# A change to a kernel

A Trainium2 kernel in Tile for eight cores. Each change is traced through the code before it is run; then its result is given, and at the end why.

## The inputs

From the reference program:

~~~python
kernel_name = 'mk_seq_preln_d1_jaxref_r8_f4f777'
_drawn_inputs = setup_float32
def setup_float32(seed: int=0):
    np.random.seed(seed)
    _w = jnp.asarray
    def _L0_attn_setup():
        import jax, jax.numpy as jnp
        import numpy as np
        import math
        D = 128
        H = 16
        HEAD_D = D // H
        T = 256
        B = 4
        key = jax.random.key(0)
        k1, k2, k3 = jax.random.split(key, 3)
        x = jax.random.normal(k1, (B, T, D), dtype=jnp.float32)
        w_attn = jax.random.normal(k2, (D, D + 2 * HEAD_D), dtype=jnp.float32) * (1.0 / math.sqrt(D))
        w_proj = jax.random.normal(k3, (D, D), dtype=jnp.float32) * (1.0 / math.sqrt(D))
        return {'x': x, 'w_attn': w_attn, 'w_proj': w_proj}
    _L0_attn_in = _L0_attn_setup()
    def _L0_ffn_setup():
        import jax, jax.numpy as jnp
        import numpy as np
        DIM = 128
        HEADS = 8
        NUM_EXPERTS = 8192
        NUM_KEYS = 32
        DIM_KEY = 64
        TOPK = 16
        def _rmsnorm(v, g):
            scale = jnp.sqrt(jnp.asarray(v.shape[-1], v.dtype))
            n = jnp.maximum(jnp.linalg.norm(v, axis=-1, keepdims=True), 1e-12)
            return v / n * g * scale
        key = jax.random.key(0)
        ks = jax.random.split(key, 6)
        B, N = (2, 64)
        x = jax.random.normal(ks[0], (B, N, DIM), dtype=jnp.float32)
        gamma = jnp.ones((DIM,), dtype=jnp.float32)
        wq = jax.random.normal(ks[1], (2 * HEADS * DIM_KEY, DIM), dtype=jnp.float32) * 0.02
        keys = jax.random.normal(ks[2], (HEADS, NUM_KEYS, 2, DIM_KEY), dtype=jnp.float32) * 0.02
        table_down = jax.random.normal(ks[3], (NUM_EXPERTS, DIM), dtype=jnp.float32) * 0.02
        table_up = jax.random.normal(ks[4], (NUM_EXPERTS, DIM), dtype=jnp.float32) * 0.02
        return {'x': x, 'gamma': gamma, 'wq': wq, 'keys': keys, 'table_down': table_down, 'table_up': table_up}
    _L0_ffn_in = _L0_ffn_setup()
    _d = {'L0_attn_x': _L0_attn_in['x'], 'L0_attn_w_attn': _L0_attn_in['w_attn'], 'L0_attn_w_proj': _L0_attn_in['w_proj'], 'L0_ffn_gamma': _L0_ffn_in['gamma'], 'L0_ffn_wq': _L0_ffn_in['wq'], 'L0_ffn_keys': _L0_ffn_in['keys'], 'L0_ffn_table_down': _L0_ffn_in['table_down'], 'L0_ffn_table_up': _L0_ffn_in['table_up']}
    _x0 = _d['L0_attn_x']
    _d['L0_attn_x'] = jax.random.normal(jax.random.fold_in(jax.random.key(0), 1), (16, 256, 128), dtype=_x0.dtype)
    del _x0
    return _d
def setup_float32(seed=0):
    import zlib
    import numpy as np
    out = dict(_drawn_inputs(seed))
    spreads = {'L0_ffn_gamma': (1.0, 0.6)}
    factors = {'L0_ffn_wq': 8.0, 'L0_ffn_keys': 8.0, 'L0_ffn_table_down': 8.0, 'L0_ffn_table_up': 8.0}
    for name, (base, spread) in spreads.items():
        noise = np.random.default_rng([zlib.crc32(name.encode()), seed]).standard_normal(out[name].shape)
        drawn = base * np.exp(spread * noise) if base else spread * noise
        out[name] = jnp.asarray(drawn.astype(out[name].dtype))
    for name, factor in factors.items():
        out[name] = (out[name] * factor).astype(out[name].dtype)
    return out
def setup_inputs():
    return {k: jnp.asarray(v).astype(jnp.bfloat16) for k, v in setup_float32(0).items()}
~~~

## The kernel

This version passes the check below.

~~~python
import contextlib
import numpy as np
import ml_dtypes
import concourse.bass as bass
import concourse.tile as tile
from concourse import mybir
F32 = mybir.dt.float32
BF16 = mybir.dt.bfloat16
ALU = mybir.AluOpType
ACTF = mybir.ActivationFunctionType
AX = mybir.AxisListType
H = 16
FH = 8
NE = 1024
NEG = -1e30
SCALE = 1.0 / (8.0 ** 0.5)
SAFE = 60.0
STEEP = 2.0 ** 23
HALVES = (slice(0, 512), slice(512, 1024))
ACT_HEADS = ((0, 1, 2, 4, 6), (1, 4, 6), (2,), (7,))
ORDER = "E0 S2 A1 S2 E0 S3 A1 S3 A1 S3 A2 S3 A1 A2 E1 A2 A3 E1 A2 A3 E2 A3 E2 A3 E3 E3"
BRANCH = (mybir.EngineType.PE, mybir.EngineType.DVE, mybir.EngineType.Activation, mybir.EngineType.Pool)
def input_shard_spec():
    return {"L0_attn_x": (("core_a", "core_b", "hbm"), None, None)}
def _constants():
    ident = np.eye(128, dtype=np.float32)
    sel = np.zeros((128, 32, 32), np.float32)
    for r in range(128):
        p, k = (r // 32) % 2, r % 32
        if p == 0:
            sel[r, k, :] = 1.0
        else:
            sel[r, :, k] = 1.0
    mask_kq = np.where(np.arange(128)[:, None] > np.arange(128)[None, :], NEG, 0.0)
    rows = np.zeros((128, 9), np.float32)
    rows[np.arange(128), np.arange(128) // 16] = 1.0
    rows[8::16, 8] = 1.0
    return ident, sel.reshape(128, 1024), np.concatenate([np.zeros((128, 128)), mask_kq.T], axis=1), rows
def kernel(tc, ins, outs):
    nc = tc.nc
    x_in = ins["L0_attn_x"]
    w_attn = ins["L0_attn_w_attn"]
    w_proj = ins["L0_attn_w_proj"]
    gamma = ins["L0_ffn_gamma"]
    wq = ins["L0_ffn_wq"]
    keys = ins["L0_ffn_keys"]
    t_down = ins["L0_ffn_table_down"]
    t_up = ins["L0_ffn_table_up"]
    out = outs[0]
    bf = lambda a: np.ascontiguousarray(a).astype(ml_dtypes.bfloat16)
    ident_np, sel_np, mqk_np, rows_np = _constants()
    with tc.tile_pool(name="const", bufs=1) as cp, \
            tc.tile_pool(name="act", bufs=1) as ap, \
            tc.tile_pool(name="work", bufs=2) as wp, \
            tc.tile_pool(name="ps", bufs=1, space=bass.MemoryType.PSUM) as ps, \
            contextlib.ExitStack() as gather:
        const = lambda a, name: nc.inline_tensor(a, name=name)[:, :]
        x_sb = cp.tile([128, 4, 128], BF16, name="x_sb")
        nc.sync.dma_start(out=x_sb[:, 0:2], in_=x_in[0].rearrange("(n p) d -> p n d", p=128))
        wa = cp.tile([128, 144], BF16, name="wa")
        nc.scalar.dma_start(out=wa[:], in_=w_attn[:, :])
        nc.sync.dma_start(out=x_sb[:, 2:4], in_=x_in[1].rearrange("(n p) d -> p n d", p=128))
        gam = cp.tile([128, 1], BF16, name="gam")
        nc.scalar.dma_start(out=gam[:], in_=gamma.rearrange("(d o) -> d o", o=1))
        ident = cp.tile([128, 128], BF16, name="ident")
        nc.sync.dma_start(out=ident[:], in_=const(bf(ident_np), "c_ident"))
        rows = cp.tile([128, 9], F32, name="rows")
        nc.scalar.dma_start(out=rows[:], in_=const(rows_np, "c_rows"))
        key_sb = cp.tile([128, 2, 128], BF16, name="key_sb")
        nc.sync.dma_start(out=key_sb[:], in_=keys.rearrange("(a h) k p d -> (h k) a (p d)", a=2))
        wq_sb = cp.tile([128, 8, 128], BF16, name="wq_sb")
        wq_v = wq.rearrange("(p h d) e -> p d h e", p=2, h=8)
        nc.sync.dma_start(out=wq_sb[0:64], in_=wq_v[0])
        nc.sync.dma_start(out=wq_sb[64:128], in_=wq_v[1])
        wpj = cp.tile([128, 128], BF16, name="wpj")
        nc.sync.dma_start(out=wpj[:], in_=w_proj[:, :])
        identf = cp.tile([128, 128], F32, name="identf")
        nc.sync.dma_start(out=identf[:], in_=const(ident_np, "c_identf"))
        sel = cp.tile([128, 1024], BF16, name="sel")
        nc.sync.dma_start(out=sel[:], in_=const(bf(sel_np), "c_sel"))
        nident = cp.tile([128, 128], BF16, name="nident")
        nc.sync.dma_start(out=nident[:], in_=const(bf(-ident_np), "c_nident"))
        wd_sb = cp.tile([128, 8, 128], BF16, name="wd_sb")
        nc.sync.dma_start(out=wd_sb[:], in_=t_down[0:NE, :].rearrange("(c p) d -> p c d", p=128))
        wu_sb = cp.tile([128, 8, 128], BF16, name="wu_sb")
        nc.sync.dma_start(out=wu_sb[:], in_=t_up[0:NE, :].rearrange("(c p) d -> p c d", p=128))
        mqk = cp.tile([128, 256], BF16, name="mqk")
        nc.sync.dma_start(out=mqk[:], in_=const(bf(mqk_np), "c_mqk"))
        mhalf = cp.tile([128, 4], F32, name="mhalf")
        nc.gpsimd.memset(mhalf[:], -0.5)
        one = cp.tile([128, 4], F32, name="one")
        nc.gpsimd.memset(one[:], 1.0)
        nc.gpsimd.tensor_tensor(out=one[:], in0=one[:], in1=mhalf[:], op=ALU.pow)
        wqa = cp.tile([128, 2, 4, 2, 16], BF16, name="wqa")
        nc.gpsimd.memset(wqa[:], 0.0)
        kpw = cp.tile([128, 2, 4, 2, 16], BF16, name="kpw")
        nc.gpsimd.memset(kpw[:], 0.0)
        nc.gpsimd.tensor_copy(out=wqa[:, :, :, :, 0:8].rearrange("p s g j d -> p (g j) s d"),
                              in_=wa[:, 0:128].rearrange("p (a s d) -> p a s d", s=2, d=8))
        for j in range(2):
            nc.gpsimd.tensor_copy(out=kpw[:, j, :, j, 0:8],
                                  in_=wa[:, 128:136].unsqueeze(1).broadcast_to([128, 4, 8]))
        gamf = cp.tile([128, 1], F32, name="gamf")
        va = ap.tile([128, 4, 9], BF16, name="va")
        nc.gpsimd.memset(va[:], 1.0)
        def stats(src, name):
            mv = ap.tile([128, 4, 2], F32, name="mv_" + name)
            st = ap.tile([128, 4, 6], F32, name="st_" + name)
            return st, mv
        st1, mv1 = stats(None, "a")
        rs1 = ap.tile([128, 4], F32, name="rs1")
        ln1 = ap.tile([128, 4, 128], BF16, name="ln1")
        lT = ap.tile([128, 512], BF16, name="lT")
        pt = lambda shape, dt, name: ps.tile(shape, dt, tag="big", offset=0, bufs=2, name=name)
        pm = lambda shape, dt, name: ps.tile(shape, dt, tag="m", offset=8192, bufs=2, name=name)
        pw = lambda shape, dt, name: ps.tile(shape, dt, tag="wt", offset=12288, bufs=1, name=name)
        pa = lambda shape, dt, name: ps.tile(shape, dt, tag="a", offset=12288, bufs=2, name=name)
        pd0 = lambda shape, dt, name: ps.tile(shape, dt, tag="d0", offset=0, bufs=2, name=name)
        pd = lambda shape, dt, name: ps.tile(shape, dt, tag="d", offset=0, bufs=3, name=name)
        qa = ap.tile([128, 2, 512], BF16, name="qa")
        kp = ap.tile([128, 2, 512], BF16, name="kp")
        qk = ap.tile([128, 2, 3], F32, name="qk")
        def project(b):
            for t in (2 * b, 2 * b + 1):
                nc.vector.bn_stats(out=st1[:, t, :], in_=x_sb[:, t, :])
                nc.vector.bn_aggr(out=mv1[:, t, :], in_=st1[:, t, :])
            rs = rs1[:, 2 * b:2 * b + 2]
            nc.vector.tensor_scalar(out=rs, in0=mv1[:, 2 * b:2 * b + 2, 1], scalar1=1e-5, scalar2=None, op0=ALU.add)
            nc.gpsimd.tensor_tensor(out=rs, in0=rs, in1=mhalf[:, 0:2], op=ALU.pow)
            lT_ps = pt([128, 256], BF16, "lT_ps")
            for t in (2 * b, 2 * b + 1):
                nc.vector.tensor_scalar(out=ln1[:, t, :], in0=x_sb[:, t, :], scalar1=mv1[:, t, 0:1],
                                        scalar2=rs1[:, t:t + 1], op0=ALU.subtract, op1=ALU.mult)
                nc.tensor.transpose(lT_ps[:, (t % 2) * 128:(t % 2) * 128 + 128], ln1[:, t, :], ident[:])
            c = slice(256 * b, 256 * b + 256)
            nc.scalar.copy(out=lT[:, c], in_=lT_ps[:])
            new = pa if b == 0 else pm
            q_ps, k_ps = new([128, 2, 256], F32, "q_ps")[:], new([128, 2, 256], F32, "k_ps")[:]
            for s in range(2):
                nc.tensor.matmul(q_ps[:, s, :], lhsT=wqa[:, s].rearrange("p a b c -> p (a b c)"), rhs=lT[:, c],
                                 start=True, stop=True)
            for j in range(2):
                nc.tensor.matmul(k_ps[:, j, :], lhsT=kpw[:, j].rearrange("p a b c -> p (a b c)"), rhs=lT[:, c],
                                 start=True, stop=True)
            nc.scalar.copy(out=qa[:, :, c], in_=q_ps)
            nc.vector.tensor_scalar(out=kp[:, :, c], in0=k_ps, scalar1=rows[:, 8:9], scalar2=None, op0=ALU.add)
            return q_ps, k_ps
        def bounds(b, q_ps, k_ps):
            nc.vector.tensor_reduce(out=qk[:, b, 0:2], in_=q_ps, axis=AX.X, op=ALU.max, apply_absolute_value=True)
            nc.vector.tensor_reduce(out=qk[:, b, 2:3], in_=k_ps.rearrange("p a b -> p (a b)"), axis=AX.X, op=ALU.max,
                                    apply_absolute_value=True)
        x1 = ap.tile([128, 4, 128], F32, name="x1")
        st2, mv2 = stats(None, "b")
        f2 = ap.tile([128, 4], F32, name="f2")
        xnT = ap.tile([128, 512], F32, name="xnT")
        xnTb = ap.tile([128, 512], BF16, name="xnTb")
        pT = [[ap.tile([128, H, 128], BF16, name="pT%d_%d" % (t, kt)) for kt in range(t % 2 + 1)] for t in range(4)]
        def scores_steps(t):
            b, qt = t // 2, t % 2
            q0 = t * 128
            for kt in range(qt + 1):
                k0 = (2 * b + kt) * 128
                p_t = pT[t][kt]
                for hh in range(2):
                    s_ps = pt([128, 2, 2, 2, 128], F32, "sT_ps")
                    for gl in range(2):
                        g = 2 * hh + gl
                        for j in range(2):
                            nc.tensor.matmul(s_ps[:, gl, j], lhsT=kp[32 * g:32 * g + 32, j, k0:k0 + 128],
                                             rhs=qa[32 * g:32 * g + 32, :, q0:q0 + 128],
                                             start=(j == 0), stop=(j == 1), skip_group_check=True)
                    nc.scalar.activation(out=p_t[:, hh * 8:hh * 8 + 8, :],
                                         in_=s_ps[:].rearrange("p g j s k -> p (g j s) k"), func=ACTF.Exp, scale=SCALE)
                    if kt == qt:
                        nc.gpsimd.affine_select(out=p_t[:, hh * 8:hh * 8 + 8, :], in_=p_t[:, hh * 8:hh * 8 + 8, :],
                                                pattern=[[0, 8], [1, 128]], compare_op=ALU.is_ge, fill=0.0,
                                                base=0, channel_multiplier=-1)
                    yield
        def scores(t):
            for _ in scores_steps(t):
                pass
        def attend_steps(t):
            b, qt = t // 2, t % 2
            q0 = t * 128
            y_ps = pa([128, H, 9], F32, "y_ps")
            for h in range(H):
                for kt in range(qt + 1):
                    nc.tensor.matmul(y_ps[:, h, :], lhsT=pT[t][kt][:, h, :], rhs=va[:, 2 * b + kt, :],
                                     start=(kt == 0), stop=(kt == qt))
            rden = wp.tile([128, H], F32, tag="rden", name="rden")
            nc.vector.reciprocal(out=rden[:], in_=y_ps[:, :, 8])
            y = wp.tile([128, H, 8], BF16, tag="y", name="y")
            nc.vector.tensor_tensor(out=y[:], in0=y_ps[:, :, 0:8],
                                    in1=rden[:].unsqueeze(2).broadcast_to([128, H, 8]), op=ALU.mult)
            yield
            yT_ps = pa([128, 128], BF16, "yT_ps")
            nc.tensor.transpose(yT_ps[:], y[:].rearrange("p a b -> p (a b)"), ident[:])
            yT = wp.tile([128, 128], BF16, tag="yT", name="yT")
            nc.vector.tensor_copy(out=yT[:], in_=yT_ps[:])
            yield
            pj_ps = pa([128, 128], F32, "pj_ps")
            nc.tensor.matmul(pj_ps[:], lhsT=yT[:], rhs=wpj[:], start=True, stop=True)
            nc.vector.tensor_tensor(out=x1[:, t, :], in0=pj_ps[:], in1=x_sb[:, t, :], op=ALU.add)
            nc.vector.bn_stats(out=st2[:, t, :], in_=x1[:, t, :])
            nc.vector.bn_aggr(out=mv2[:, t, :], in_=st2[:, t, :])
            tmp = wp.tile([128, 1], F32, tag="vtmp", name="vtmp")
            nc.vector.tensor_scalar(out=tmp[:], in0=mv2[:, t, 1:2], scalar1=1e-24 * 1e-5 / 128.0, scalar2=None,
                                    op0=ALU.max)
            nc.gpsimd.tensor_tensor(out=f2[:, t:t + 1], in0=tmp[:], in1=mhalf[:, 0:1], op=ALU.pow)
            xn = wp.tile([128, 128], F32, tag="xn", name="xn")
            nc.vector.tensor_scalar(out=xn[:], in0=x1[:, t, :], scalar1=mv2[:, t, 0:1],
                                    scalar2=f2[:, t:t + 1], op0=ALU.subtract, op1=ALU.mult)
            yield
            xT_ps = pa([128, 128], F32, "xT_ps")
            nc.tensor.transpose(xT_ps[:], xn[:], identf[:])
            nc.scalar.activation(out=xnT[:, q0:q0 + 128], in_=xT_ps[:], func=ACTF.Copy, scale=gamf[:, 0:1])
            nc.gpsimd.tensor_copy(out=xnTb[:, q0:q0 + 128], in_=xnT[:, q0:q0 + 128])
            yield
        def attend(t):
            for _ in attend_steps(t):
                pass
        gel = ap.tile([128, 8, 512], BF16, name="gel")
        hm = ap.tile([128, 2, 4, 512], BF16, name="hm")
        fin = ap.tile([128, 4, 128], BF16, name="fin")
        bc = lambda a, n: a.broadcast_to([128, 8, n])
        wdT = cp.tile([128, 1024], BF16, name="wdT")
        def prep_down():
            wdT_ps = pm([128, 1024], BF16, "wdT_ps")
            for c in range(8):
                nc.tensor.transpose(wdT_ps[:, c * 128:(c + 1) * 128], wd_sb[:, c, :], ident[:])
            nc.scalar.copy(out=wdT[:], in_=wdT_ps[:])
        def gelu_all():
            for c in range(0, 8, 2):
                h_ps = pd([128, 2, 512], F32, "h_ps")
                for i in range(2):
                    nc.tensor.matmul(h_ps[:, i, :], lhsT=wdT[:, (c + i) * 128:(c + i + 1) * 128], rhs=xnTb[:],
                                     start=True, stop=True)
                last = nc.scalar.activation(out=gel[:, c:c + 2, :], in_=h_ps[:], func=ACTF.Gelu)
            return last
        keep = [{} for _ in range(4)]
        def sims_steps(t):
            ts = slice(t * 128, t * 128 + 128)
            m_ps = pm([128, 4, 128], F32, "m_ps")
            for i in range(4):
                nc.tensor.matmul(m_ps[:, i, :], lhsT=wk[:, 2 * i:2 * i + 2].rearrange("p a b c -> p (a b c)"),
                                 rhs=xnT[:, ts], start=True, stop=True)
            hi = wp.tile([128, 4, 128], BF16, tag="hi", bufs=2, name="hi")
            nc.scalar.copy(out=hi[:], in_=m_ps[:])
            mid = wp.tile([128, 4, 128], BF16, tag="mid", bufs=2, name="mid")
            nc.vector.tensor_tensor(out=mid[:], in0=m_ps[:], in1=hi[:], op=ALU.subtract)
            yield
            s_ps = pm([128, 4, 128], F32, "sim_ps")
            for i in range(4):
                nc.tensor.matmul(s_ps[:, i, :], lhsT=hi[:, i, :], rhs=ident[:], start=True, stop=False)
                nc.tensor.matmul(s_ps[:, i, :], lhsT=mid[:, i, :], rhs=ident[:], start=False, stop=True)
            sm = wp.tile([128, 8, 2, 32], F32, tag="sm", bufs=4, name="sm")
            nc.scalar.copy(out=sm[:].rearrange("p h s k -> p (h s k)"), in_=s_ps[:].rearrange("p a b -> p (a b)"))
            for a in range(2):
                nc.sync.dma_start(out=hm[0:64, a, :, ts], in_=hi[64 * a:64 * a + 64])
                nc.sync.dma_start(out=hm[64:128, a, :, ts], in_=mid[64 * a:64 * a + 64])
            keep[t]["sm"] = sm
            yield
        def top_a(t):
            sm = keep[t]["sm"]
            t8 = wp.tile([128, 8, 2, 8], F32, tag="t8", bufs=4, name="t8")
            low = wp.tile([128, 8, 32], F32, tag="low", bufs=4, name="low")
            for h in range(FH):
                for p in range(2):
                    nc.vector.max(out=t8[:, h, p, :], in_=sm[:, h, p, :])
                nc.vector.match_replace(out=low[:, h, :], in_to_replace=t8[:, h, 1, :], in_values=sm[:, h, 1, :],
                                        imm_value=NEG)
            x8, y8 = t8[:, :, 0, :], t8[:, :, 1, :]
            nm = wp.tile([128, 8], F32, tag="nm", bufs=4, name="nm")
            nc.vector.scalar_tensor_tensor(out=nm[:], in0=x8[:, :, 0], scalar=-1.0, in1=y8[:, :, 0],
                                           op0=ALU.mult, op1=ALU.subtract)
            cd = wp.tile([128, 8, 93], F32, tag="cd", bufs=4, name="cd")
            wide = nc.vector if t == 0 else nc.gpsimd
            wide.tensor_tensor(out=cd[:, :, 0:32], in0=sm[:, :, 0, :], in1=bc(y8[:, :, 0:1], 32), op=ALU.add)
            wide.tensor_tensor(out=cd[:, :, 32:64], in0=low[:], in1=bc(x8[:, :, 0:1], 32), op=ALU.add)
            o = 64
            for a0, a1, b0, b1 in ((0, 2, 1, 8), (2, 8, 1, 2), (2, 5, 2, 5)):
                na, nb = a1 - a0, b1 - b0
                nc.gpsimd.tensor_tensor(out=cd[:, :, o:o + na * nb].rearrange("p h (a b) -> p h a b", a=na),
                                        in0=x8[:, :, a0:a1].unsqueeze(3).broadcast_to([128, 8, na, nb]),
                                        in1=y8[:, :, b0:b1].unsqueeze(2).broadcast_to([128, 8, na, nb]), op=ALU.add)
                o += na * nb
            assert o == 93
            keep[t].update(nm=nm, cd=cd)
        def top_b(t):
            nm, cd = keep[t]["nm"], keep[t]["cd"]
            top = wp.tile([128, 8, 16], F32, tag="top", bufs=4, name="top")
            for h in range(FH):
                nc.vector.max(out=top[:, h, 0:8], in_=cd[:, h, :])
                nc.vector.match_replace(out=cd[:, h, :], in_to_replace=top[:, h, 0:8], in_values=cd[:, h, :],
                                        imm_value=2 * NEG)
                nc.vector.max(out=top[:, h, 8:16], in_=cd[:, h, :])
            ex = wp.tile([128, 8, 16], F32, tag="ex", bufs=4, name="ex")
            nc.gpsimd.tensor_tensor(out=ex[:], in0=top[:], in1=bc(nm[:].unsqueeze(2), 16), op=ALU.add)
            keep[t]["exp"] = nc.scalar.activation(out=ex[:], in_=ex[:], func=ACTF.Exp)
            z = wp.tile([128, 8], F32, tag="z", bufs=4, name="z")
            nc.vector.tensor_reduce(out=z[:], in_=ex[:], axis=AX.X, op=ALU.add)
            nc.vector.reciprocal(out=z[:], in_=z[:])
            th = wp.tile([128, 8], F32, tag="th", bufs=4, name="th")
            nc.vector.tensor_scalar(out=th[:], in0=ex[:, :, 15], scalar1=1.0 - 3e-5, scalar2=None, op0=ALU.mult)
            tl = wp.tile([128, 8], F32, tag="tl", bufs=4, name="tl")
            nc.vector.tensor_scalar(out=tl[:], in0=top[:, :, 15], scalar1=-3e-5, scalar2=STEEP,
                                    op0=ALU.add, op1=ALU.mult)
            dg = wp.tile([128, 8, 128], BF16, tag="dg", bufs=4, name="dg")
            for h in range(FH):
                nc.gpsimd.tensor_scalar(out=dg[:, h, :], in0=ident[:], scalar1=z[:, h:h + 1], scalar2=1.0,
                                        op0=ALU.mult, op1=ALU.mult)
            keep[t].update(th=th, tl=tl, dg=dg)
        def dense_s(t, h):
            ts = slice(t * 128, t * 128 + 128)
            s_ps = (pd if t else pd0)([128, 1024], F32, "d_ps")
            on_act = h in ACT_HEADS[t]
            for i in HALVES:
                nc.tensor.matmul(s_ps[:, i], lhsT=hm[:, h % 2, h // 2, ts], rhs=sel[:, i], start=True, stop=not on_act,
                                 skip_group_check=True)
            return s_ps
        def dense_m(t, h, s_ps):
            nm, th, tl = (keep[t][k] for k in ("nm", "th", "tl"))
            m = wp.tile([128, 1024], BF16, tag="mm", bufs=4, name="m")
            if h in ACT_HEADS[t]:
                n = wp.tile([128, 1024], BF16, tag="nn", bufs=2, name="n")
                nc.scalar.activation(out=n[:], in_=s_ps[:], func=ACTF.Relu, scale=-STEEP, bias=tl[:, h:h + 1])
                for i in HALVES:
                    nc.tensor.matmul(s_ps[:, i], lhsT=nident[:], rhs=n[:, i], start=False, stop=True,
                                     skip_group_check=True)
                last = nc.scalar.activation(out=m[:], in_=s_ps[:], func=ACTF.Exp, bias=nm[:, h:h + 1])
            else:
                e = wp.tile([128, 1024], F32, tag="e", bufs=4, name="e")
                last = nc.scalar.activation(out=e[:], in_=s_ps[:], func=ACTF.Exp, bias=nm[:, h:h + 1])
                nc.vector.scalar_tensor_tensor(out=m[:], in0=e[:], scalar=th[:, h:h + 1], in1=e[:],
                                               op0=ALU.is_ge, op1=ALU.mult)
            return m, last
        def dense_w(t, h, m, wt_ps):
            dg = keep[t]["dg"]
            for c in range(8):
                nc.tensor.matmul(wt_ps[:, c, :], lhsT=m[:, c * 128:(c + 1) * 128], rhs=dg[:, h, :],
                                 start=(h == 0 and c % 4 == 0), stop=(h == FH - 1), skip_group_check=True)
        def finish(t, wt_ps):
            ts = slice(t * 128, t * 128 + 128)
            g = wp.tile([128, 8, 128], BF16, tag="g", name="g")
            o_ps = pm([128, 128], F32, "o_ps") if t == 3 else None
            for c0 in (0, 4):
                cs = slice(c0, c0 + 4)
                nc.vector.tensor_tensor(out=g[:, cs], in0=wt_ps[:, cs], in1=gel[:, cs, ts], op=ALU.mult)
            if o_ps is None:
                o_ps = pw([128, 128], F32, "o_ps")
            for c in range(8):
                nc.tensor.matmul(o_ps[:], lhsT=g[:, c, :], rhs=wu_sb[:, c, :], start=(c == 0), stop=(c == 7))
            nc.vector.tensor_tensor(out=fin[:, t, :], in0=o_ps[:], in1=x1[:, t, :], op=ALU.add)
        p0 = project(0)
        p1 = project(1)
        scores(0)
        v_ps = pm([128, 4, 8], F32, "v_ps")
        for t in range(4):
            nc.tensor.matmul(v_ps[:, t, :], lhsT=lT[:, t * 128:(t + 1) * 128], rhs=wa[:, 136:144],
                             start=True, stop=True)
        nc.vector.tensor_copy(out=va[:, :, 0:8], in_=v_ps[:])
        bounds(0, *p0)
        bounds(1, *p1)
        qkm = ap.tile([128, 2, 2], F32, name="qkm")
        nc.vector.tensor_tensor(out=qkm[:], in0=qk[:, :, 0:2], in1=qk[:, :, 2:3].broadcast_to([128, 2, 2]), op=ALU.mult)
        b_ps = pm([1, 4, 8], F32, "b_ps")
        for i in range(4):
            nc.tensor.matmul(b_ps[:, i, :], lhsT=qkm[:, i // 2, i % 2:i % 2 + 1], rhs=rows[:, 0:8], start=True, stop=True)
        bnd = ap.tile([1, 1], F32, name="bnd")
        nc.vector.tensor_reduce(out=bnd[:], in_=b_ps[:].rearrange("p a b -> p (a b)"), axis=AX.X, op=ALU.max)
        safe = ap.tile([1, 1], mybir.dt.int32, name="safe")
        nc.vector.tensor_scalar(out=safe[:], in0=bnd[:], scalar1=SAFE / SCALE, scalar2=None, op0=ALU.is_le)
        kT_ps = pm([128, 256], BF16, "kT_ps")
        for a in range(2):
            nc.tensor.transpose(kT_ps[:, a * 128:(a + 1) * 128], key_sb[:, a, :], ident[:])
        keyT = cp.tile([128, 8, 32], BF16, name="keyT")
        nc.scalar.copy(out=keyT[:].rearrange("p a b -> p (a b)"), in_=kT_ps[:])
        wk = cp.tile([128, 8, 2, 32], F32, name="wk")
        w_ps = pw([128, 2, 16, 32], F32, "w_ps")
        for p in range(2):
            for h in range(FH):
                nc.tensor.matmul(w_ps[:, p, h, :], lhsT=wq_sb[64 * p:64 * p + 64, h, :],
                                 rhs=keyT[64 * p:64 * p + 64, h, :], start=True, stop=True)
        nc.scalar.copy(out=wk[:].rearrange("p h s k -> p s h k"), in_=w_ps[:, :, 0:8, :])
        nc.gpsimd.tensor_copy(out=gamf[:], in_=gam[:])
        attend(0)
        scores(1)
        flag = nc.values_load(safe[0:1, 0:1], engines=BRANCH,
                              skip_runtime_bounds_check_because="a flag, only compared with zero")
        with tc.If(flag == 0):
            nmx = ap.tile([128, 4, 2, 4, 2, 16], BF16, name="nmx")
            nc.vector.memset(nmx[:], 0.0)
            for t in range(4):
                b, qt = t // 2, t % 2
                q0, k0, nk = t * 128, 256 * b, 128 * (qt + 1)
                for g in range(4):
                    s_ps = pt([128, 2, 512], F32, "s_ps")
                    for s in range(2):
                        nc.tensor.matmul(s_ps[:, s, 0:2 * nk], lhsT=qa[32 * g:32 * g + 32, s, q0:q0 + 128],
                                         rhs=kp[32 * g:32 * g + 32, :, k0:k0 + nk], start=True, stop=True)
                    sv = s_ps[:, :, 0:2 * nk].rearrange("p s (j k) -> p s j k", j=2)
                    msk = wp.tile([128, 2, 2, 256], F32, tag="msk", bufs=2, name="msk")
                    mv_ = msk[:, :, :, 0:nk]
                    for s in range(2):
                        nc.vector.tensor_tensor(out=mv_[:, s], in0=sv[:, s], op=ALU.add,
                                                in1=mqk[:, 256 - nk:256].unsqueeze(1).broadcast_to([128, 2, nk]))
                    nc.vector.tensor_reduce(out=nmx[:, t, :, g, :, 8], in_=mv_, axis=AX.X, op=ALU.max, negate=True)
            q2_ps = pw([128, 2, 512], F32, "q2_ps")
            for s in range(2):
                nc.tensor.matmul(q2_ps[:, s, :], lhsT=wqa[:, s].rearrange("p a b c -> p (a b c)"), rhs=lT[:],
                                 start=True, stop=False, skip_group_check=True)
                for t in range(4):
                    nc.tensor.matmul(q2_ps[:, s, t * 128:t * 128 + 128], lhsT=nmx[:, t, s].rearrange("p a b c -> p (a b c)"),
                                     rhs=ident[:], start=False, stop=(t == 3), skip_group_check=True)
            nc.vector.tensor_copy(out=qa[:], in_=q2_ps[:])
            scores(0)
            attend(0)
            scores(1)
        steps = {}
        for t in range(4):
            steps["A", t], steps["E", t], steps["S", t] = attend_steps(t), sims_steps(t), scores_steps(t)
        with tc.manual_schedule(engines={mybir.EngineType.PE}):
            for what in ORDER.split():
                next(steps[what[0], int(what[1])])
        top_a(0)
        top_b(0)
        prep_down()
        top_a(1)
        every = [ap.tile([128, 8, 128], BF16, name="every%d" % t) for t in range(4)]
        out_v = out.rearrange("(r b) (n p) d -> b n p r d", r=8, p=128)
        cc = gather.enter_context(tc.collective(replica_groups=[list(range(8))], shared_outs=[e[:] for e in every],
                                                sems=4))
        def send(t):
            cc.remote_dma_broadcast_einops(every[t][:], fin[:, t, :], remote_sem=cc.sems[t], repeat="R p f -> S p R f")
            cc.wait_inc(cc.sems[t], 16, acquire=[every[t][:]])
            nc.sync.dma_start(out=out_v[t // 2, t % 2], in_=every[t][:])
        units = [(t, h) for t in range(4) for h in range(FH)]
        wts = {}
        EXTRA = {(0, 1): [(top_b, 1)], (0, 3): [(top_a, 2)], (0, 5): [(top_a, 3)], (1, 1): [(top_b, 2)],
                 (1, 5): [(top_b, 3)]}
        with contextlib.ExitStack() as order:
            s_of = {u: dense_s(*u) for u in units[:2]}
            for n, u in enumerate(units):
                t, h = u
                if h == 0:
                    wts[t] = pw([128, 8, 128], F32, "wt_ps")
                if (t, h) in EXTRA:
                    for f, a in EXTRA[t, h]:
                        f(a)
                m, last = dense_m(t, h, s_of.pop(u))
                if n + 2 < len(units) and n != FH - 1:
                    v = units[n + 2]
                    s_of[v] = dense_s(*v)
                dense_w(t, h, m, wts[t])
                if n == FH - 1:
                    with tc.issue_after(last.ins):
                        last = gelu_all()
                    order.enter_context(tc.issue_after(last.ins))
                    v = units[n + 2]
                    s_of[v] = dense_s(*v)
                if h == FH - 1:
                    finish(t, wts[t])
                    send(t)
~~~

## The check

Each version is built for the chip and then run in the instruction-level simulator with its race detector on. The run must end, and the outputs must be finite and agree with the reference within bounds. A version can fail by a data race, a semaphore race, a deadlock, NaN or inf, wrong values, a read of memory that it has not written, or a refusal by the build. The simulator fills memory that was never written with NaN and refuses most reads of bytes that still belong to an earlier tile. Tile gives a tile its slot at its first write; tiles of one tag take their slots in the order in which the code first writes them, while other ready work may be reordered; a deadlock over slots is found when the kernel is built.

## Change 1, to the kernel above

~~~diff
--- before.py
+++ after.py
@@ -18,7 +18,7 @@
 STEEP = 2.0 ** 23
 HALVES = (slice(0, 512), slice(512, 1024))
 ACT_HEADS = ((0, 1, 2, 4, 6), (1, 4, 6), (2,), (7,))
-ORDER = "E0 S2 A1 S2 E0 S3 A1 S3 A1 S3 A2 S3 A1 A2 E1 A2 A3 E1 A2 A3 E2 A3 E2 A3 E3 E3"
+ORDER = "E0 A1 S3 A1 S3 E0 T0 A1 S3 A1 S3 A2 E1 A2 E1 A2 A2 A3 E2 A3 E2 A3 A3 E3 E3"
 BRANCH = (mybir.EngineType.PE, mybir.EngineType.DVE, mybir.EngineType.Activation, mybir.EngineType.Pool)
 def input_shard_spec():
     return {"L0_attn_x": (("core_a", "core_b", "hbm"), None, None)}
@@ -115,6 +115,11 @@
         pm = lambda shape, dt, name: ps.tile(shape, dt, tag="m", offset=8192, bufs=2, name=name)
         pw = lambda shape, dt, name: ps.tile(shape, dt, tag="wt", offset=12288, bufs=1, name=name)
         pa = lambda shape, dt, name: ps.tile(shape, dt, tag="a", offset=12288, bufs=2, name=name)
+        pe = lambda name: ps.tile([128, 4, 128], F32, tag="e", offset=10240, bufs=1, name=name)
+        p_y = lambda: ps.tile([128, H, 9], F32, tag="y", offset=8192, bufs=1, name="y_ps")
+        p_yT = lambda: ps.tile([128, 128], BF16, tag="yT", offset=8768, bufs=1, name="yT_ps")
+        p_pj = lambda: ps.tile([128, 128], F32, tag="pj", offset=9024, bufs=1, name="pj_ps")
+        p_xT = lambda: ps.tile([128, 128], F32, tag="xT", offset=9536, bufs=1, name="xT_ps")
         pd0 = lambda shape, dt, name: ps.tile(shape, dt, tag="d0", offset=0, bufs=2, name=name)
         pd = lambda shape, dt, name: ps.tile(shape, dt, tag="d", offset=0, bufs=3, name=name)
         qa = ap.tile([128, 2, 512], BF16, name="qa")
@@ -155,10 +160,15 @@
         xnT = ap.tile([128, 512], F32, name="xnT")
         xnTb = ap.tile([128, 512], BF16, name="xnTb")
         pT = [[ap.tile([128, H, 128], BF16, name="pT%d_%d" % (t, kt)) for kt in range(t % 2 + 1)] for t in range(4)]
-        def scores_steps(t):
+        def causal(t, hh):
+            p_t = pT[t][t % 2]
+            nc.gpsimd.affine_select(out=p_t[:, hh * 8:hh * 8 + 8, :], in_=p_t[:, hh * 8:hh * 8 + 8, :],
+                                    pattern=[[0, 8], [1, 128]], compare_op=ALU.is_ge, fill=0.0,
+                                    base=0, channel_multiplier=-1)
+        def scores_steps(t, select=True):
             b, qt = t // 2, t % 2
             q0 = t * 128
-            for kt in range(qt + 1):
+            for kt in reversed(range(qt + 1)):
                 k0 = (2 * b + kt) * 128
                 p_t = pT[t][kt]
                 for hh in range(2):
@@ -171,18 +181,16 @@
                                              start=(j == 0), stop=(j == 1), skip_group_check=True)
                     nc.scalar.activation(out=p_t[:, hh * 8:hh * 8 + 8, :],
                                          in_=s_ps[:].rearrange("p g j s k -> p (g j s) k"), func=ACTF.Exp, scale=SCALE)
-                    if kt == qt:
-                        nc.gpsimd.affine_select(out=p_t[:, hh * 8:hh * 8 + 8, :], in_=p_t[:, hh * 8:hh * 8 + 8, :],
-                                                pattern=[[0, 8], [1, 128]], compare_op=ALU.is_ge, fill=0.0,
-                                                base=0, channel_multiplier=-1)
+                    if kt == qt and select:
+                        causal(t, hh)
                     yield
-        def scores(t):
-            for _ in scores_steps(t):
+        def scores(t, select=True):
+            for _ in scores_steps(t, select):
                 pass
         def attend_steps(t):
             b, qt = t // 2, t % 2
             q0 = t * 128
-            y_ps = pa([128, H, 9], F32, "y_ps")
+            y_ps = p_y()
             for h in range(H):
                 for kt in range(qt + 1):
                     nc.tensor.matmul(y_ps[:, h, :], lhsT=pT[t][kt][:, h, :], rhs=va[:, 2 * b + kt, :],
@@ -193,12 +201,12 @@
             nc.vector.tensor_tensor(out=y[:], in0=y_ps[:, :, 0:8],
                                     in1=rden[:].unsqueeze(2).broadcast_to([128, H, 8]), op=ALU.mult)
             yield
-            yT_ps = pa([128, 128], BF16, "yT_ps")
+            yT_ps = p_yT()
             nc.tensor.transpose(yT_ps[:], y[:].rearrange("p a b -> p (a b)"), ident[:])
             yT = wp.tile([128, 128], BF16, tag="yT", name="yT")
             nc.vector.tensor_copy(out=yT[:], in_=yT_ps[:])
             yield
-            pj_ps = pa([128, 128], F32, "pj_ps")
+            pj_ps = p_pj()
             nc.tensor.matmul(pj_ps[:], lhsT=yT[:], rhs=wpj[:], start=True, stop=True)
             nc.vector.tensor_tensor(out=x1[:, t, :], in0=pj_ps[:], in1=x_sb[:, t, :], op=ALU.add)
             nc.vector.bn_stats(out=st2[:, t, :], in_=x1[:, t, :])
@@ -211,7 +219,7 @@
             nc.vector.tensor_scalar(out=xn[:], in0=x1[:, t, :], scalar1=mv2[:, t, 0:1],
                                     scalar2=f2[:, t:t + 1], op0=ALU.subtract, op1=ALU.mult)
             yield
-            xT_ps = pa([128, 128], F32, "xT_ps")
+            xT_ps = p_xT()
             nc.tensor.transpose(xT_ps[:], xn[:], identf[:])
             nc.scalar.activation(out=xnT[:, q0:q0 + 128], in_=xT_ps[:], func=ACTF.Copy, scale=gamf[:, 0:1])
             nc.gpsimd.tensor_copy(out=xnTb[:, q0:q0 + 128], in_=xnT[:, q0:q0 + 128])
@@ -240,7 +248,7 @@
         keep = [{} for _ in range(4)]
         def sims_steps(t):
             ts = slice(t * 128, t * 128 + 128)
-            m_ps = pm([128, 4, 128], F32, "m_ps")
+            m_ps = pe("m_ps")
             for i in range(4):
                 nc.tensor.matmul(m_ps[:, i, :], lhsT=wk[:, 2 * i:2 * i + 2].rearrange("p a b c -> p (a b c)"),
                                  rhs=xnT[:, ts], start=True, stop=True)
@@ -249,12 +257,13 @@
             mid = wp.tile([128, 4, 128], BF16, tag="mid", bufs=2, name="mid")
             nc.vector.tensor_tensor(out=mid[:], in0=m_ps[:], in1=hi[:], op=ALU.subtract)
             yield
-            s_ps = pm([128, 4, 128], F32, "sim_ps")
+            s_ps = pe("sim_ps")
             for i in range(4):
                 nc.tensor.matmul(s_ps[:, i, :], lhsT=hi[:, i, :], rhs=ident[:], start=True, stop=False)
                 nc.tensor.matmul(s_ps[:, i, :], lhsT=mid[:, i, :], rhs=ident[:], start=False, stop=True)
             sm = wp.tile([128, 8, 2, 32], F32, tag="sm", bufs=4, name="sm")
-            nc.scalar.copy(out=sm[:].rearrange("p h s k -> p (h s k)"), in_=s_ps[:].rearrange("p a b -> p (a b)"))
+            copy = nc.scalar.copy if t else nc.vector.tensor_copy
+            copy(out=sm[:].rearrange("p h s k -> p (h s k)"), in_=s_ps[:].rearrange("p a b -> p (a b)"))
             for a in range(2):
                 nc.sync.dma_start(out=hm[0:64, a, :, ts], in_=hi[64 * a:64 * a + 64])
                 nc.sync.dma_start(out=hm[64:128, a, :, ts], in_=mid[64 * a:64 * a + 64])
@@ -280,7 +289,7 @@
             o = 64
             for a0, a1, b0, b1 in ((0, 2, 1, 8), (2, 8, 1, 2), (2, 5, 2, 5)):
                 na, nb = a1 - a0, b1 - b0
-                nc.gpsimd.tensor_tensor(out=cd[:, :, o:o + na * nb].rearrange("p h (a b) -> p h a b", a=na),
+                wide.tensor_tensor(out=cd[:, :, o:o + na * nb].rearrange("p h (a b) -> p h a b", a=na),
                                         in0=x8[:, :, a0:a1].unsqueeze(3).broadcast_to([128, 8, na, nb]),
                                         in1=y8[:, :, b0:b1].unsqueeze(2).broadcast_to([128, 8, na, nb]), op=ALU.add)
                 o += na * nb
@@ -376,15 +385,17 @@
         keyT = cp.tile([128, 8, 32], BF16, name="keyT")
         nc.scalar.copy(out=keyT[:].rearrange("p a b -> p (a b)"), in_=kT_ps[:])
         wk = cp.tile([128, 8, 2, 32], F32, name="wk")
-        w_ps = pw([128, 2, 16, 32], F32, "w_ps")
         for p in range(2):
+            w_ps = pa([128, 8, 32], F32, "w_ps")
             for h in range(FH):
-                nc.tensor.matmul(w_ps[:, p, h, :], lhsT=wq_sb[64 * p:64 * p + 64, h, :],
+                nc.tensor.matmul(w_ps[:, h, :], lhsT=wq_sb[64 * p:64 * p + 64, h, :],
                                  rhs=keyT[64 * p:64 * p + 64, h, :], start=True, stop=True)
-        nc.scalar.copy(out=wk[:].rearrange("p h s k -> p s h k"), in_=w_ps[:, :, 0:8, :])
+            copy = nc.vector.tensor_copy if p else nc.scalar.copy
+            copy(out=wk[:, :, p, :], in_=w_ps[:])
         nc.gpsimd.tensor_copy(out=gamf[:], in_=gam[:])
         attend(0)
         scores(1)
+        scores(2, select=False)
         flag = nc.values_load(safe[0:1, 0:1], engines=BRANCH,
                               skip_runtime_bounds_check_because="a flag, only compared with zero")
         with tc.If(flag == 0):
@@ -416,14 +427,19 @@
             scores(0)
             attend(0)
             scores(1)
+            scores(2, select=False)
+        causal(2, 0)
+        causal(2, 1)
         steps = {}
         for t in range(4):
             steps["A", t], steps["E", t], steps["S", t] = attend_steps(t), sims_steps(t), scores_steps(t)
         with tc.manual_schedule(engines={mybir.EngineType.PE}):
             for what in ORDER.split():
-                next(steps[what[0], int(what[1])])
-        top_a(0)
-        top_b(0)
+                if what[0] == "T":
+                    top_a(int(what[1]))
+                    top_b(int(what[1]))
+                else:
+                    next(steps[what[0], int(what[1])])
         prep_down()
         top_a(1)
         every = [ap.tile([128, 8, 128], BF16, name="every%d" % t) for t in range(4)]
~~~

### Trace

**Step 1. Hunks in order.**
- `ORDER`: S2 leaves, `T0` enters, and the A/E/S interleaving changes.
- Five PSUM tags: `e` (offset 10240), `y` (8192), `yT` (8768), `pj` (9024), `xT` (9536), each with bufs=1.
- `causal` is split out, `select` is added, and the kt loop is reversed.
- The attend tiles leave tag `a` for `p_y`, `p_yT`, `p_pj`, `p_xT`.
- `m_ps` and `sim_ps` leave tag `m` for `e`. The `sm` copy of t=0 goes to VectorE.
- The three small sums of `cd` use `wide`.
- `w_ps` becomes two `pa` tiles, copied by ScalarE and VectorE.
- `scores(2, select=False)` comes before the If and inside it. `causal(2, 0)` and `causal(2, 1)` follow.
- `top_a(0)` and `top_b(0)` move into the manual block.

**Step 2. ORDER counted.** `attend_steps` yields four times, and the string holds four each of A1, A2 and A3. `sims_steps` yields twice, and E0 to E3 occur twice each. S3 occurs four times, for two kt by two hh. After the last yield no code remains in any generator, so none loses a tail. `steps["S", 2]` is created but never advanced, so it emits nothing. E1 starts after the fourth A1, E2 after the fourth A2 and E3 after the fourth A3. E0 rests on `attend(0)`. The second E0 sets `keep[0]["sm"]` just before `T0`. A2's first step needs `pT[2]`, which `scores(2, select=False)` and both `causal` calls write earlier. A3 starts after the fourth S3. Every producer therefore precedes its reader.

**Step 3. The mask of t=2.** Does `pT[2]` get masked on both branches? If the If is not taken, `scores(2, select=False)` wrote the Exp values of both halves and the two `causal` calls mask them. If it is taken, `qa` is rewritten, the same call writes `pT[2][0]` again, and the masks come afterwards. `pT[t][t % 2]` is `pT[2][0]` for t=2 and `pT[3][1]` for t=3, which is the kt == qt tile. With the reversed loop, t=3 writes kt=1 first (steps 1 and 2, masked) and then kt=0. The matmuls of `attend_steps` still run kt=0 with start and kt=1 with stop. No mask is missing or applied twice.

**Step 4. wk.** `w_ps` is 8 x 32 x 4 = 1024 bytes. Tag `a` has two slots of 2048 bytes, set by `project(0)`, at 12288 and 14336, so banks 6 and 7. The p=0 matmuls use rows 0..63 and the p=1 matmuls rows 64..127, which are different row tiles. The PSUM page of the Trainium skill warns that different row tiles may not write one bank at once. Can both tiles fall in one bank? Two live tiles of the tag hold different slots, and a reused slot comes only after the copy `copy(out=wk[:, :, p, :], in_=w_ps[:])`. Both sides of that copy are [128, 8, 32], and p is the s index of `wk`. The whole of `wk` is written before E0.

**Step 5. Tag `e`.** `m_ps` and `sim_ps` are 4 x 128 x 4 = 2048 bytes, bank 5 exactly, with one slot. The first trip writes `m_ps`. ScalarE copies `hi`, VectorE forms `mid`, and the slot frees. The sim matmuls need `mid` anyway. Trip E1 then needs `sim_ps` of t=0 released by the VectorE copy to `sm`, which needs no later matmul. E3 behaves the same way. Each group is `start=True, stop=False` and then `start=False, stop=True` at once on the same columns, so no other clear comes between. Bank 5 is also slot 1 of `m`. `v_ps`, `b_ps` and `kT_ps` are read out by instructions that need no E step, and `wdT_ps` by one copy. No cycle of slots appears.

**Step 6. Bytes in bank 4.** `y` is 16 x 9 x 4 = 576, giving 8192..8768. `yT` is 256, to 9024. `pj` is 512, to 9536. `xT` is 512, to 10048, below 10240. No tile crosses the bank, and every offset divides by four. If slots are padded to a bank, as Tile pads PSUM, the padded ranges overlap each other and bank 5. That only adds waits. Every one of these tiles is read by VectorE or ScalarE work that needs no later PE instruction, so such waits resolve in PE order.

**Step 7. Written-bits in bank 4.** Could a clear from `yT`, `pj` or `xT` fall between kt=0 and kt=1 of a `y_ps` head? For t=1 and t=3, head h runs kt=0 with start and kt=1 next, and the PE order is the code's in the manual block. The clear of head h+1 touches bits only, after head h is complete. In `attend(0)` each head has one matmul. The sums hold.

**Step 8. Collisions in bank 4.** Within one t the chain is serial: the transpose to `yT` needs `y`, `pj` needs the copy of `yT`, and `xT` needs `xn`. Across t it is not serial by data. At `A2 A2 A3` the PE writes `xT_ps` at 9536 and next `y_ps` of t=3 at 8192, while ScalarE reads `xT_ps` through `nc.scalar.activation(out=xnT...`. The bytes are disjoint and the bank is the same. The Trainium skill's PSUM page counts a PE write beside a ScalarE read in one bank and quadrant as a collision even at disjoint columns. Does anything order them? Nothing in the data does: `pT[3]` and `va` may be ready and slot `y` is free. What remains is Tile's own handling, which generates bank-level dependencies and pads PSUM tiles to a bank. With a padded extent, 8192..10240 meets `xT`'s slot, and `y_ps` waits for its release. Passing code with overlapping tags (`big`, `d`, `m`) shows that waits cross tags by address. How an offset inside a bank is treated is in no printed line. This remains the one open access.

**Step 9. VectorE operands.** In `top_a(0)`, `wide` is VectorE, with outputs of partition plus three free dimensions and zero-step inputs, all fp32 in SBUF at partition 0. That is the three-dimensional `tensor_tensor` form. The sums fill columns 64..93. `cd` is complete before `top_b(0)`. Neither function contains a PE instruction, so the manual block's PE order is untouched. Their `wp` tags have four slots for four t.

**Step 10. Later tiles.** `wdT_ps` takes an `m` slot and `pd` takes 0..12288. Their overlap with `e` and with the bank-4 tiles follows the same release by address, and each of those tiles has finite readers. `q2_ps` and `wt_ps` share 12288 with `w_ps`, whose copies are issued long before.

**Step 11. Weighing.** Order, masks, slots, groups and operand forms close. The riskiest access is PE's `y_ps` write of t=3 beside ScalarE's read of `xT_ps` of t=2 in bank 4. It is closed only by Tile's wait for the release of `xT`'s slot, if slots are padded to a bank, since the printed lines add no edge. A bank conflict is the first alternative, and a build refusal of the inner offsets the second. The forecast leans to a pass.

Verdict before the run: it passes the check (chance of passing: 60 in 100).

### Result

The version was refused by the build.

~~~text
AssertionError: offset=8768 for "yT_ps" in pool "ps" must be at least 0 and a multiple of 2048, the PSUM bank size
~~~

## Trying a fix

The message refuses offset=8768 for `yT_ps` in pool `ps`: an offset must be a multiple of 2048. The change packed four attend tiles into one bank by bytes: `p_y` at 8192 = 4 x 2048, then 8192 + 576 = 8768 in `p_yT`. That line set off the refusal. The same slip stands in `p_pj` (9024) and `p_xT` (9536). A repair has to give each tag a bank start. Bank 4, at 8192, keeps the attend tiles out of tag `a` and apart from tag `e` at 10240. Their first writes then follow the code, each waiting for the earlier tile's last use. Inside one t the four already form a data chain, and no two attends are interleaved in `ORDER`, so sharing the bytes closes no cycle.

~~~diff
--- before.py
+++ after.py
@@ -118,7 +118,7 @@
         pe = lambda name: ps.tile([128, 4, 128], F32, tag="e", offset=10240, bufs=1, name=name)
         p_y = lambda: ps.tile([128, H, 9], F32, tag="y", offset=8192, bufs=1, name="y_ps")
-        p_yT = lambda: ps.tile([128, 128], BF16, tag="yT", offset=8768, bufs=1, name="yT_ps")
-        p_pj = lambda: ps.tile([128, 128], F32, tag="pj", offset=9024, bufs=1, name="pj_ps")
-        p_xT = lambda: ps.tile([128, 128], F32, tag="xT", offset=9536, bufs=1, name="xT_ps")
+        p_yT = lambda: ps.tile([128, 128], BF16, tag="yT", offset=8192, bufs=1, name="yT_ps")
+        p_pj = lambda: ps.tile([128, 128], F32, tag="pj", offset=8192, bufs=1, name="pj_ps")
+        p_xT = lambda: ps.tile([128, 128], F32, tag="xT", offset=8192, bufs=1, name="xT_ps")
         pd0 = lambda shape, dt, name: ps.tile(shape, dt, tag="d0", offset=0, bufs=2, name=name)
         pd = lambda shape, dt, name: ps.tile(shape, dt, tag="d", offset=0, bufs=3, name=name)
~~~

All offsets are now multiples of 2048, and each of the four tiles fits one bank. Overlap also orders `y_ps` of t=3 behind the ScalarE read of `xT_ps` of t=2, the access that step 8 left open. The new waits rest on VectorE or ScalarE readers that need no later PE instruction. The risk left is a second fault behind the refusal, in the If arm or the manual block; none is visible, so a pass is likelier. Chance of passing: 82 in 100.

The patched version passed the check.

The run confirms that the refusal came from the offsets alone: with three of them moved to 8192 the version builds and passes, though it was not run on a chip. The patch cures the fault. It gives up the separate bytes inside bank 4, so each attend tile now waits for the last use of the one before. Tag `a`, in banks 6 and 7, would have been another bank-aligned home, as before the change.

## Why change 1 failed

The rule that decides the case is stated by the build: a PSUM pool offset must be a bank start, whatever the tile's size and whichever bytes of the bank are free. Before the change every `offset=` in the pool was 0, 8192 or 12288, and the attend tiles sat in tag `a`, whose two slots are one bank each, so none could begin inside a bank.

On a chip. The build refuses this version, so no program exists and nothing reaches a chip.

The trace in hindsight. Step 6 went wrong. It tested the offsets with "every offset divides by four" and then assumed that padding to a bank "only adds waits". Whether a pool tile may start inside a bank at all was not checked there. Step 8 noticed that treatment of such an offset was unprinted, and step 11 ranked "a build refusal of the inner offsets" second, below a bank conflict. Step 11 also counted slots among the points that close, which was false, because it rested on step 6.

The printed code gave the clue: every offset of the passing kernel (0, 8192, 12288) is a multiple of 2048, and the Trainium skill's PSUM page gives 2 KiB as the bank.

Step 8's worry, `y_ps` of t=3 written beside the read of `xT_ps` of t=2, does not arise in the patched version: both tiles start at 8192 and overlap in bytes, so the later write waits for the read. In the refused version that pair was not run. Step 8 was also wrong to call it the one open access. At `A1 S3 A2` the PE writes `y_ps` of t=2 with nothing in the data to order it behind the read of `xT_ps` of t=1, and the shared start at 8192 orders that pair too.

To carry over. When a change adds PSUM pool tiles with explicit offsets, divide each offset by 2048 before reasoning about overlap. Several small results that share a bank belong in slices of one tile, or in tiles that all start at the bank's first byte and take turns.
